# A change to a kernel

A Trainium2 kernel in raw Bass. Each change is traced through the code before it is run; then its result is given, and at the end why.

## The kernel

This version passes the check below. Parts that the changes do not touch are left out, as marked.

~~~python
from contextlib import ExitStack
import numpy as np
import concourse.bass as bass
from concourse import mybir
F32 = mybir.dt.float32
BF16 = mybir.dt.bfloat16
I32 = mybir.dt.int32
ALU = mybir.AluOpType
ACT = mybir.ActivationFunctionType
X = mybir.AxisListType.X
P = 128
D = 128
B, S, SC = 4, 256, 1601
TT = B * S // P
KT = (SC + P - 1) // P
SCP = KT * P
HEADS = 16
# ... lines 18 to 25 left out
VCOLS = 9
MAX_ROW = 96
FF3, RANK = 512, 32
def pipelined(eng, total, unroll, lag, step, peel=1):
    for v in range(min(peel, total // unroll)):
        for k in range(unroll):
            step(v, k)
    if total > unroll * peel:
        with eng.Fori(peel, total // unroll) as v:
            for k in range(unroll):
                step(v, k)
    for i in range(total, total + lag):
        step(i // unroll, i % unroll)
class Link:
    def __init__(self, eng, sem, per_step=0):
        self.eng, self.sem, self.per_step = eng, sem, per_step
        self.base, self.n = 0, 0
    def at(self, t):
# ... lines 44 to 48 left out
class Core:
    def __init__(self, nc, ctx, inp):
        self.nc, self.ctx, self.inp = nc, ctx, inp
# ... lines 52 to 55 left out
        self.ctxT = self.sb(ctx, "ctxT", [P, B, SCP], F32)
# ... lines 57 to 60 left out
        self.bank = [ctx.enter_context(nc.psum_tensor(f"bank{i}", [P, 512], F32)) for i in range(4)]
        self.wide = [ctx.enter_context(nc.psum_tensor(f"wide{i}", [P, 1024], F32)) for i in range(2)]
        self.bank += [w[:, 512 * i:512 * (i + 1)] for w in self.wide for i in range(2)]
    def sb(self, ctx, name, shape, dt):
        return ctx.enter_context(self.nc.sbuf_tensor(name, shape, dt))
    def sem(self, name):
        self.sems.append(self.nc.alloc_semaphore(name=name))
        return self.sems[-1]
# ... lines 69 to 72 left out
def start_stage(core):
    nc = core.nc
    loaded, made = core.sem("start_loaded"), core.sem("start_made")
    with nc.Block() as block:
        @block.sync
# ... lines 78 to 91 stand in the diff
    nc = core.nc
    loaded, affine_in = core.sem(name + "_loaded"), core.sem(name + "_affine_in")
    chain, dev_ready, dev_done = core.sem(name + "_chain"), core.sem(name + "_var"), core.sem(name + "_std")
    normed, turned, copied = core.sem(name + "_normed"), core.sem(name + "_turned"), core.sem(name + "_copied")
    with ExitStack() as ctx:
# ... lines 97 to 102 left out
        block = ctx.enter_context(nc.Block())
        @block.sync
        def _(sp):
            n = 0
            if affine:
                for i in range(2):
                    sp.dma_start(wb[:, i, :], affine[i].partition_broadcast(P)).then_inc(affine_in, 16)
            for tile, dram in loads:
                sp.dma_start(tile, dram).then_inc(loaded, 16)
                n += 1
            if n:
                sp.wait_ge(loaded, 16 * n)
        @block.scalar
        def _(act):
            act.wait_ge(dev_ready, 1)
            act.activation(std[:, :], var[:, :], ACT.Sqrt).then_inc(dev_done, 1)
            if dstT is not None:
                act.wait_ge(turned, 1)
                act.activation(dstT[:, 0:512], core.bank[0][:, :], ACT.Copy).then_inc(copied, 1)
        @block.tensor
        def _(pe):
            if dstT is not None:
                for t in range(TT):
                    pe.wait_ge(normed, t + 1)
                    ins = pe.transpose(core.bank[t // 4][:, (t % 4) * P:(t % 4 + 1) * P], dst[:, t, :], core.ident[:, :])
                    if t % 4 == 3:
                        ins.then_inc(turned, 1)
        @block.vector
        def _(dve):
# ... lines 132 to 154 left out
                    ins = dve.tensor_tensor(dst[:, t, :], dst[:, t, :], wb[:, 1, :], ALU.add)
                ins.then_inc(normed, 1)
            dve.wait_ge(normed, TT)
# ... lines 158 to 164 stand in the diff
    kts = cols // P
    ck = cols // 4 if from_ctx else 512
    n_ck = cols // ck
    groups = [(g, min(4, kts - g)) for g in range(0, kts, 4)]
    ng = len(groups)
    q_ready, q_evac = core.sem(name + "_q_ready"), core.sem(name + "_q_evac")
    k_ready, k_evac = core.sem(name + "_k_ready"), core.sem(name + "_k_evac")
    v_ready, v_evac = core.sem(name + "_v_ready"), core.sem(name + "_v_evac")
    ctx_in = [core.sem(f"{name}_ctx_in{i}") for i in range(2)]
# ... lines 174 to 179 stand in the diff
        ctxb = core.sb(ctx, name + "_ctxb", [P, 2, cols], F32) if from_ctx else None
        qf = core.sb(ctx, name + "_qf", [P, B * S], F32)
        qp = core.sb(ctx, name + "_qp", [P, 3, B * S], BF16)
        kf = core.sb(ctx, name + "_kf", [P, 2, cols], F32)
        kp = core.sb(ctx, name + "_kp", [P, 2, 3, cols], BF16)
# ... lines 185 to 190 stand in the diff
                def load(v, k):
                    if isinstance(v, int) and 2 * v + k >= nb:
                        return
                    if not isinstance(v, int) or v > 0:
# ... lines 195 to 202 stand in the diff
                    pool.dma_start(q_stack[:, j, i, :, :], qp[:, j, :]).then_inc(q_stored, 16)
            def store(v, k):
                b = 2 * v + k
                pool.wait_ge(part3, b + 1)
                for i in range(3):
                    pool.dma_start(k_parts[b, :, i, :, :], kp[:, k, i, :]).then_inc(k_stored[k], 16)
                pool.wait_ge(v_evac, ng * (b + 1))
                pool.wait_ge(ones_in, 1)
                pool.dma_start(v_rows[b, :, :, :], vb[:, k, :, :]).then_inc(v_stored[k], 16)
# ... lines 212 to 216 left out
            for k in range(min(nb, 2)):
                pool.wait_ge(k_stored[k], 48 * max(nb // 2, 1))
                pool.wait_ge(v_stored[k], 16 * max(nb // 2, 1))
# ... lines 220 to 247 left out
        def _(act):
            act.wait_ge(q_evac, 2)
            act.activation(qp[:, 0, :], qf[:, :], ACT.Copy).then_inc(qpart1, 1)
            act.wait_ge(qrest, 1)
            act.activation(qp[:, 1, :], qf[:, :], ACT.Copy).then_inc(qpart2, 1)
            def step(v, k):
# ... lines 254 to 257 left out
                for c in range(n_ck):
                    act.wait_ge(k_ready, n_ck * b + c + 1)
                    act.activation(kf[:, k, c * ck:(c + 1) * ck], kbank[c % 2][:, 0:ck], ACT.Identity,
                                   bias=bias[:, 1:2]).then_inc(k_evac, 1)
                act.wait_ge(k_evac, n_ck * (b + 1))
# ... lines 263 to 274 stand in the diff
                dve.wait_ge(q_ready, c + 1)
                dve.tensor_scalar(qf[:, c * 512:(c + 1) * 512], qbank[c][:, :], bias[:, 0:1], scale,
                                  ALU.add, ALU.mult).then_inc(q_evac, 1)
            dve.memset(vb[:, :, :, :].rearrange("p k h (t d) -> p (k h t) d", d=VCOLS)[:, :, 8:9], 1.0).then_inc(ones_in, 1)
# ... lines 279 to 284 left out
            def step(v, k):
                b = 2 * v + k
                first = isinstance(v, int) and v == 0
                for g, (kt, m) in enumerate(groups):
                    dve.wait_ge(v_ready, ng * b + g + 1)
                    if g == 0 and not first:
                        dve.wait_ge(v_stored[k], 16 * v)
                    out = vb[:, k, :, kt * VCOLS:(kt + m) * VCOLS].rearrange("p h (t d) -> p t h d", d=VCOLS)[:, :, :, 0:8]
                    src = vbank[g % 2][:, 0:m * P].rearrange("p (t h d) -> p t h d", t=m, h=HEADS)
                    for j in range(m):
                        ins = dve.tensor_copy(out[:, j], src[:, j])
# ... lines 296 to 308 stand in the diff
    tiles = 2 * units
    UN = 8
    RING = UN // 2
    EXP, TURN, RECIP, PV, OUT, ACC = 1, 3, 3, 4, 5, 6
# ... lines 313 to 315 left out
    ng = len(groups)
    col_tile = max(dh, 32)
    lanes = min(P // col_tile, kts)
    loaded = [core.sem(f"{name}_loaded{i}") for i in range(RING)]
    v_loaded = [core.sem(f"{name}_v_loaded{i}") for i in range(RING)]
# ... lines 321 to 325 left out
    s_bank, t_bank, u_bank, o_bank = core.bank[0:4], core.bank[4:6], core.bank[6], core.bank[7]
    with ExitStack() as ctx:
        sc = core.sb(ctx, name + "_sc", [P, 4, nk], F32)
        pr = core.sb(ctx, name + "_pr", [P, 4, kts * P], F32)
        prT = core.sb(ctx, name + "_prT", [P, 2, kts, P], F32)
# ... lines 331 to 335 left out
        block = ctx.enter_context(nc.Block())
# ... lines 337 to 340 left out
        def place(u):
            return (u // heads, u % heads) if heads > 1 else (u, 0)
# ... lines 343 to 346 left out
        def _(sp):
            def step(v, k):
                u = RING * v + k
                if not isinstance(v, int) or v > 0:
                    sp.wait_ge(scores_ready, nch * (2 * u - 6))
                load_operands(sp, *place(u), k, loaded[k])
                if not isinstance(v, int) or v > 0:
                    sp.wait_ge(pv_done, 2 * u - 6)
                load_values(sp, *place(u), k, v_loaded[k])
            pipelined(sp, units, RING, 0, step)
# ... lines 357 to 424 left out
        def _(act):
            copy = lambda out, src: act.activation(out, src, ACT.Copy)
            def step(v, k):
                if live(v, k, TURN):
                    copy_group(act, copy, v, k, 0)
                if live(v, k, EXP):
# ... lines 431 to 436 left out
                    act.activation(pr[:, slot, 0:nk], sc[:, slot, :], ACT.Exp, bias=nmx[:, slot:slot + 1],
                                   scale=1.0, accum_out=tot[:, slot:slot + 1]).then_inc(exp_done, 1)
# ... lines 439 to 443 left out
        def _(dve):
# ... lines 445 to 448 left out
            def maxima(v, k, cs):
                t = UN * v + k
                for c in cs:
                    at, w = chunks[c]
# ... lines 453 to 458 left out
            def step(v, k):
# ... lines 460 to 469 left out
                if live(v, k, OUT):
                    t = UN * v + k - OUT
                    dve.wait_ge(pv_done, t + 1)
                    dve.tensor_copy(u_sb[:, (k - OUT) % 2, :], u_bank[:, 0:P]).then_inc(u_out, 1)
# ... lines 474 to 481 left out
                if live(v, k, RECIP):
                    slot = (k - RECIP) % 4
# ... lines 484 to 490 stand in the diff
    peel = 2 if OUT + 1 >= ring else 1
    units, kts = B * HEADS, (nk + P - 1) // P
    if mask:
        w = (nk + 3) // 4
        pieces = [[(qt, c, min(w, nk - c))] for qt in range(2) for c in range(0, nk, w)]
    else:
        pieces = [[(0, 0, nk), (1, 0, nk)]]
    npc = len(pieces)
    groups = [(g, min(4, kts - g)) for g in range(0, kts, 4)]
    ng = len(groups)
# ... lines 501 to 508 stand in the diff
     u_out, wo_done, recip_done, acc_done, setup, passed) = (core.sem(f"{name}_{s}") for s in names)
    s_bank, u_bank, o_bank = core.bank[0:2], core.bank[2], core.bank[3]
    shared = ng > 1
    r_bank = o_bank if shared else core.bank[5]
    with ExitStack() as ctx:
        junk = core.sb(ctx, name + "_junk", [P, 2, nk], F32) if mask else None
        prT = core.sb(ctx, name + "_prT", [P, 2, kts, S], F32)
        mx = core.sb(ctx, name + "_mx", [P, 2, 2, npc // 2], F32) if mask else None
        nmx = core.sb(ctx, name + "_nmx", [P, 2, 2], F32)
        rest = core.sb(ctx, name + "_rest", [P, 2], F32)
# ... lines 519 to 521 left out
        u_sb = core.sb(ctx, name + "_u", [P, 2, S], F32)
        block = ctx.enter_context(nc.Block())
        def live(v, k, lag):
# ... lines 525 to 543 stand in the diff
                if not live(v, k, 0):
                    return
# ... lines 546 to 557 stand in the diff
                u, c = ring * v + k - EXP, (k - EXP) % ring
                bank = core.wide[(ng * (k - EXP) + g) % 2]
                kt, m = groups[g]
                if g == 0:
                    pe.wait_ge(rows_in, u + 1)
                if not (isinstance(v, int) and ng * u + g < 2):
                    pe.wait_ge(exp_done, ng * u + g - 1)
                for j in range(m):
                    at, keys = (kt + j) * P, min(P, nk - (kt + j) * P)
# ... lines 567 to 586 stand in the diff
            def step(v, k):
                for g in range(ng):
                    score_piece(v, k, per * g)
                    if live(v, k, EXP):
                        turned_group(v, k, g)
                    for n in range(1, per):
                        score_piece(v, k, per * g + n)
# ... lines 594 to 600 stand in the diff
                        pe.wait_ge(acc_done, 2 * u + 2)
                        for qt in range(2):
                            ins = pe.matmul(o_bank[:, qt * (D + 1):(qt + 1) * (D + 1)], u_sb[:, (k - OUT) % 2, qt * P:(qt + 1) * P],
                                            wo[:, h, :], start=True, stop=True)
                        ins.then_inc(wo_done, 1)
                    if g == r_at and live(v, k, ROWS):
                        u = ring * v + k - ROWS
                        pe.wait_ge(cut_done, u + 1)
                        if shared and live(v, k, OUT):
                            pe.wait_ge(acc_done, 2 * (ring * v + k - OUT) + 4)
                        if not first(v, k, ROWS, 1):
                            pe.wait_ge(rows_in, u)
# ... lines 613 to 618 left out
        def _(act):
            def step(v, k):
                if live(v, k, OUT):
                    u = ring * v + k - OUT
                    act.wait_ge(pv_done, u + 1)
                    if not first(v, k, OUT, 2):
                        act.wait_ge(wo_done, u - 1)
                    act.activation(u_sb[:, (k - OUT) % 2, :], u_bank[:, 0:S], ACT.Copy).then_inc(u_out, 1)
                for g, (kt, m) in enumerate(groups):
                    if live(v, k, EXP):
# ... lines 629 to 631 left out
                        if g == 0 and not first(v, k, EXP, 2):
                            act.wait_ge(pv_done, u - 1)
                        act.wait_ge(turned_ready, ng * u + g + 1)
                        keys = min(P, nk - kt * P)
                        bank = core.wide[(ng * (k - EXP) + g) % 2]
                        act.activation(prT[0:keys, (k - EXP) % 2, kt:kt + m, :],
                                       bank[0:keys, 0:m * S].rearrange("p (t q) -> p t q", q=S), ACT.Exp).then_inc(exp_done, 1)
# ... lines 639 to 646 stand in the diff
            def step(v, k):
                u, c = ring * v + k, k % 2
                chain = lambda ins, n: (ins.then_inc(cut, 1), pool.wait_ge(cut, 3 * u + n))
                pool.wait_ge(max_ready, u + 1)
                if not first(v, k, 0, 2):
                    pool.wait_ge(rows_ready, u - 1)
                chain(pool.tensor_tensor(parts[:, c, :, 0], nmx[:, c, :], zero[:, :], ALU.add), 1)
                chain(pool.tensor_tensor(rest[:, :], nmx[:, c, :], parts[:, c, :, 0], ALU.subtract), 2)
                chain(pool.tensor_tensor(parts[:, c, :, 1], rest[:, :], zero[:, :], ALU.add), 3)
                pool.tensor_tensor(parts[:, c, :, 2], rest[:, :], parts[:, c, :, 1], ALU.subtract).then_inc(cut_done, 1)
            pool.memset(zero[:, :], 0.0).then_inc(setup, 1)
            pool.wait_ge(setup, 2)
            pipelined(pool, units, ring, 0, step)
        @block.vector
        def _(dve):
            if kts * P > nk:
                dve.memset(prT[:, :, kts - 1, :], 0.0)
            dve.memset(u_bank[:, 0:S], 0.0).then_inc(setup, 1)
            dve.sem_inc(acc_done, 2)
            def maximum(v, k, n):
# ... lines 667 to 671 left out
                if mask:
                    (qt, at, w), = pieces[n]
                    dve.sem_inc(passed, 1)
                    dve.tensor_tensor_reduce(junk[:, qt, at:at + w], s_bank[bank][:, 0:w], mask(qt, at, w), 1.0, LOWEST,
                                             ALU.add, ALU.max, mx[:, k % 2, qt, n % (npc // 2):n % (npc // 2) + 1]).then_inc(scores_read, 1)
# ... lines 677 to 686 left out
            def step(v, k):
                for g in range(ng):
                    if live(v, k, 0):
                        for n in range(per * g, per * (g + 1)):
# ... lines 691 to 697 stand in the diff
                        dve.reciprocal(rtot[:, (k - OUT) % 2, :], outs[:, :, D]).then_inc(recip_done, 1)
                        dve.wait_ge(recip_done, u + 1)
                        for qt in range(2):
# ... lines 701 to 704 left out
def bias_stage(core, name, acc, bv, wo_t, bo):
    nc = core.nc
    spread, mixed, added = core.sem(name + "_spread"), core.sem(name + "_mixed"), core.sem(name + "_added")
    with ExitStack() as ctx:
        bvb = core.sb(ctx, name + "_bvb", [P, P], F32)
        row = core.sb(ctx, name + "_row", [P, D], F32)
        block = ctx.enter_context(nc.Block())
        @block.tensor
        def _(pe):
            pe.wait_ge(spread, 1)
            pe.matmul(core.bank[0][:, 0:D], bvb[:, :], wo_t, start=True, stop=True).then_inc(mixed, 1)
        @block.vector
        def _(dve):
            dve.tensor_scalar(bvb[:, :], core.ones[:, :], bv, None, ALU.mult).then_inc(spread, 1)
            dve.wait_ge(mixed, 1)
            dve.tensor_tensor(row[:, :], core.bank[0][:, 0:D], bo, ALU.add).then_inc(added, 1)
            dve.wait_ge(added, 1)
            dve.tensor_tensor(acc[:, :, :], acc[:, :, :], row[:, :].unsqueeze(1).broadcast_to([P, TT, D]),
                              ALU.add).then_inc(added, 1)
            dve.wait_ge(added, 2)
def wide_project_stage(core, name, heads, dh, wq_blocks, wk_blocks, bq, scale, wv, qk_parts, v_rows):
    nc = core.nc
    blocks = heads * dh // P
# ... lines 728 to 744 left out
        block = ctx.enter_context(nc.Block())
# ... lines 746 to 752 left out
        def _(sp):
            def load_weights(v, k):
                m = 2 * v + k
                if not isinstance(v, int) or v > 0:
                    sp.wait_ge(qk_ready, 2 * per * (m - 1))
                sp.dma_start(wqb[:, k, :], wq_blocks[m]).then_inc(w_in[k], 16)
                sp.dma_start(wkb[:, k, :, :], wk_blocks[m]).then_inc(w_in[k], 16)
            over_blocks(sp, load_weights)
            def load_ctx(v, k):
                b = 2 * v + k
                if not isinstance(v, int) or v > 0:
                    sp.wait_ge(v_ready, KT * nh * (b - 1))
                sp.dma_start(ctxb[:, k, :], core.inp["ctxT"][:, b, :]).then_inc(ctx_in[k], 16)
            pipelined(sp, B, 2, 0, load_ctx)
# ... lines 767 to 816 left out
        def _(act):
            def queries(v, k):
                m = 2 * v + k
                if not isinstance(v, int) or v > 0:
                    act.wait_ge(qk_stored[k], 16 * v)
                for j in range(per):
                    for c in range(2):
                        act.wait_ge(qk_ready, 2 * per * m + 2 * j + c + 1)
                        act.activation(qk[:, k, j, c * 512:(c + 1) * 512], qkbank[c][:, :], ACT.Copy).then_inc(qk_evac, 1)
            over_blocks(act, queries)
# ... lines 827 to 875 left out
        block = ctx.enter_context(nc.Block())
        g_bank, u_bank, t_bank, d_bank = core.bank[0:2], core.bank[2:4], core.bank[4:6], core.bank[6:8]
# ... lines 878 to 919 left out
            def step(v, k):
                t = 2 * v + k
                if live(v, k, 0):
                    act.wait_ge(gu_ready, t + 1)
                    if not early(v, k, 0, 2):
                        act.wait_ge(h_quantized, t - 1)
                    act.activation(gs[:, k, :], g_bank[k][:, :], ACT.Silu, scale=fgu[:, 0, bass.ts(t, 1)]).then_inc(silu_done, 1)
                if live(v, k, 1):
                    j = 1 - k
                    act.wait_ge(h_turned, t)
                    if not early(v, k, 1, 2):
                        act.wait_ge(down_ready, t - 2)
                    act.activation(hT[:, j, :], tb[j][:, 0:FF0], ACT.Copy).then_inc(h_ready, 1)
# ... lines 933 to 999 left out
        block = ctx.enter_context(nc.Block())
# ... lines 1001 to 1006 left out
        def _(sp):
            def step(v, k):
                e = 2 * v + k
                if not isinstance(v, int) or v > 0:
                    sp.wait_ge(down_ready, 2 * (e - 1))
                sp.dma_start(w1b[:, k, :], w1[e]).then_inc(w_in[k], 16)
                sp.dma_start(w2b[:, k, :, :], w2[e]).then_inc(w_in[k], 16)
            pipelined(sp, EXPERTS, 2, 0, step)
# ... lines 1015 to 1042 left out
        def _(act):
            def step(v, k):
                i = 4 * v + k
                for c in range(4):
                    act.wait_ge(up_ready, 4 * i + c + 1)
                    if c == 0 and not early(v, k, 0, 2):
                        act.wait_ge(down_ready, i - 1)
                    act.activation(hid[:, k % 2, c, :], up_bank[c][:, :], ACT.Gelu_apprx_tanh).then_inc(gelu_done, 1)
            pipelined(act, steps, 4, 0, step)
# ... lines 1052 to 1064 left out
            def step(v, k):
                if live(v, k, 1):
                    i = 4 * v + k
                    j = (k - 1) % 4
                    e = 2 * v + (k - 1) // 2
                    dve.wait_ge(down_ready, i)
                    for q in range(4):
                        t = 4 * (j % 2) + q
                        tile = y[:, t, :]
                        if not early(v, k, 1, 2):
                            dve.wait_ge(added, 4 * (i - 3) + q + 1)
                        dve.scalar_tensor_tensor(tile, down_bank[j % 2][:, q * D:(q + 1) * D], lg[:, t, bass.ts(e, 1)],
                                                 tile, ALU.mult, ALU.add).then_inc(added, 1)
# ... lines 1078 to 1090 left out
        sb = lambda n, shape, dt: core.sb(ctx, "ffn2_" + n, shape, dt)
# ... lines 1092 to 1102 left out
        col = sb("col", [P, 1], F32)
# ... lines 1104 to 1111 left out
        block = ctx.enter_context(nc.Block())
        bank = core.bank
# ... lines 1114 to 1221 left out
def ffn3_stage(core, u1, v1, b1, u2, v2, b2):
# ... lines 1223 to 1226 left out
    with ExitStack() as ctx:
# ... lines 1228 to 1230 left out
        block = ctx.enter_context(nc.Block())
        bank = core.bank
# ... lines 1233 to 1256 left out
        def _(act):
            for c in range(2):
                for i in range(NC):
                    act.wait_ge(h_ready, NC * c + i + 1)
                    act.activation(hT[:, c, i, :], bank[2 + i][:, :], ACT.Gelu_apprx_tanh, bias=b1[:, i:i + 1]).then_inc(gelu_done, 1)
        @block.vector
        def _(dve):
            for c in range(2):
                dve.wait_ge(p_ready, c + 1)
                dve.tensor_copy(pT[:, half(c)], bank[c][0:RANK, :]).then_inc(p_out, 1)
            dve.tensor_tensor(core.x[:, :, :], core.x[:, :, :], b2.unsqueeze(1).broadcast_to([P, TT, D]), ALU.add).then_inc(biased, 1)
            for c in range(2):
                dve.wait_ge(q_ready, c + 1)
                dve.tensor_copy(qT[:, half(c)], bank[c][0:RANK, :]).then_inc(q_out, 1)
            dve.wait_ge(biased, 1)
            for c in range(2):
                dve.wait_ge(o_ready, c + 1)
                dve.tensor_tensor(core.x[:, 4 * c:4 * c + 4, :], core.x[:, 4 * c:4 * c + 4, :],
                                  bank[6 + c][:, :].rearrange("p (t d) -> p t d", d=D), ALU.add).then_inc(added, 1)
        @block.sync
        def _(sp):
            out = core.inp["out"].rearrange("(t p) d -> p t d", p=P)
            for c in range(2):
# ... lines 1280 to 1286 stand in the diff
    kts = (nk + P - 1) // P
# ... lines 1288 to 1330 stand in the diff
    per = heads // blocks
    qk = nc.dram_tensor(name + "_qk", (blocks, P, per, B * S), F32, kind="Internal").ap()
    v_rows = nc.dram_tensor(name + "_v_rows", (B, P, heads, KT * dh), F32, kind="Internal").ap()
    wide_project_stage(core, name + "_proj", heads, dh, wq_blocks, wk_blocks, bq, float(dh) ** -0.5, wv, qk, v_rows)
    with ExitStack() as ctx:
        qs = core.sb(ctx, name + "_qs", [P, 4, S], F32)
        vs = core.sb(ctx, name + "_vs", [P, 4, KT, dh], F32)
        def load(sp, b, h, k, sem):
            m, j = (h // per, h % per) if per > 1 else (h, 0)
            sp.dma_start(qs[:, k, :], qk[m, :, j, bass.ds(b * S, S)]).then_inc(sem, 16)
        def load_values(sp, b, h, k, sem):
            sp.dma_start(vs[:, k, :, :], v_rows[b, :, h, :].rearrange("p (t d) -> p t d", d=dh)).then_inc(sem, 16)
# ... lines 1343 to 1350 left out
        def _(dve):
            dve.memset(tile, 0.0).then_inc(done, 1)
            dve.wait_ge(done, 1)
LIMIT = 8
def build(nc, inp):
    with ExitStack() as top:
        core = Core(nc, top, inp)
        start_stage(core)
        def finish():
            done = core.sem("early_out")
            with nc.Block() as block:
                @block.sync
                def _(sp):
                    sp.dma_start(inp["out"].rearrange("(t p) d -> p t d", p=P), core.x[:, :, :]).then_inc(done, 16)
                    sp.wait_ge(done, 16)
        with ExitStack() as ctx:
            sb = lambda n, shape, dt=F32: core.sb(ctx, n, shape, dt)
            w, worep, wot = sb("a0_w", [P, 3, D]), sb("a0_worep", [P, HEADS, D + 1]), sb("a0_wot", [P, D])
            cols, bo = sb("a0_cols", [P, 3]), sb("a0_bo", [P, D])
            mask = sb("a0_mask", [P, 2, SC])
# ... lines 1371 to 1375 left out
            with nc.Block() as block:
                @block.vector
                def _(dve):
# ... lines 1379 to 1385 stand in the diff
        with ExitStack() as ctx:
            w = core.sb(ctx, "f0_w", [P, 3, FF0], F32)
            layernorm_stage(core, "ln0f", core.x, core.xn, loads=[(w[:, :, :], inp["f0_w"])])
# ... lines 1389 to 1392 left out
        with ExitStack() as ctx:
            sb = lambda n, shape, dt=F32: core.sb(ctx, n, shape, dt)
            wv, wot, cols, bo = sb("a1_wv", [P, D]), sb("a1_wot", [P, 1, D]), sb("a1_cols", [P, 2]), sb("a1_bo", [P, D])
# ... lines 1396 to 1406 left out
        with ExitStack() as ctx:
# ... lines 1408 to 1410 left out
            with ExitStack() as inner:
                sbi = lambda n, shape, dt=F32: core.sb(inner, n, shape, dt)
                w, worep, zeros = sbi("m1_w", [P, 3, D]), sbi("m1_worep", [P, HEADS, D + 1]), sbi("m1_zeros", [P, 512])
# ... lines 1414 to 1420 stand in the diff
                (gw[:, :], inp["e1_gw"]), (gb[:, :], inp["e1_gb"].partition_broadcast(P)),
                (rank[:, :], inp["rank"].partition_broadcast(P))])
            moe_stage(core, y, core.xnT, inp["e1_w1"], inp["e1_w2"], gw[:, :], gb[:, :], rank[:, :])
# ... lines 1424 to 1426 left out
        with ExitStack() as ctx:
            sb = lambda n, shape, dt=F32: core.sb(ctx, n, shape, dt)
            wv, worep, zeros = sb("a2_wv", [P, 1024]), sb("a2_worep", [P, HEADS, D]), sb("a2_zeros", [P, 512])
# ... lines 1430 to 1448 left out
        with ExitStack() as ctx:
            sb = lambda n, shape, dt=F32: core.sb(ctx, n, shape, dt)
            w, worep, wot = sb("a3_w", [P, 3, D]), sb("a3_worep", [P, HEADS, D + 1]), sb("a3_wot", [P, D])
            cols, bo = sb("a3_cols", [P, 3]), sb("a3_bo", [P, D])
            mask, maskT = sb("a3_mask", [P, 2, SC]), sb("a3_maskT", [P, KT, S], BF16)
            with ExitStack() as inner:
# ... lines 1455 to 1462 left out
                with nc.Block() as block:
                    @block.vector
                    def _(dve):
                        dve.tensor_scalar(mask[:, :, :], seen[:, :, :], 0.0, MASKED, ALU.is_equal,
                                          ALU.mult).then_inc(scaled3, 1)
                        dve.tensor_scalar(maskT[:, :, :], seenT[:, :, :], 0.0, MASKED, ALU.is_equal,
# ... lines 1469 to 1475 stand in the diff
            return finish()
        with ExitStack() as ctx:
# ... lines 1478 to 1484 left out
def lay_out(inputs):
    g = {k: np.asarray(v) for k, v in inputs.items()}
    a = {"x": g["x"].reshape(B * S, D), "ident": np.eye(P, dtype=np.float32)}
    ctxT = np.zeros((P, B, SCP), np.float32)
# ... lines 1489 to 1545 left out
    inp = {n: nc.dram_tensor("in_" + n, a.shape, mybir.dt.from_np(a.dtype), kind="ExternalInput").ap()
           for n, a in arrays.items()}
# ... lines 1548 to 1551 left out
~~~

## The check

Each version is built for the chip and then run in the instruction-level simulator with its race detector on. The run must end, and the outputs must be finite and agree with the reference within bounds. A version can fail by a data race, a semaphore race, a deadlock, NaN or inf, wrong values, a read of memory that it has not written, or a refusal by the build. The simulator fills memory that was never written with NaN and refuses most reads of bytes that still belong to an earlier tile.

## Change 1, to the kernel above

~~~diff
--- before.py
+++ after.py
@@ -78,14 +78,12 @@
         def _(sp):
             sp.dma_start(core.x[:, :, :], core.inp["x"].rearrange("(t p) d -> p t d", p=P)).then_inc(loaded, 16)
             sp.dma_start(core.ident[:, :], core.inp["ident"]).then_inc(loaded, 16)
-            for b in range(B):
-                sp.dma_start(core.ctxT[:, b, :], core.inp["ctxT"][:, b, :]).then_inc(loaded, 16)
-            sp.wait_ge(loaded, 16 * (2 + B))
+            sp.wait_ge(loaded, 16 * 2)
         @block.vector
         def _(dve):
             dve.memset(core.ones[:, :], 1.0)
             dve.memset(core.eps[:, :], LN_EPS)
-            dve.wait_ge(loaded, 16 * (2 + B))
+            dve.wait_ge(loaded, 16 * 2)
             dve.tensor_copy(core.identb[:, :], core.ident[:, :]).then_inc(made, 1)
             dve.wait_ge(made, 1)
 def layernorm_stage(core, name, src, dst, dstT=None, affine=None, loads=()):
@@ -158,7 +156,7 @@
             if dstT is not None:
                 dve.wait_ge(turned, 2)
                 dve.tensor_copy(dstT[:, 512:1024], core.bank[1][:, :]).then_inc(copied, 1)
-def split_project_stage(core, name, w, bias, scale, from_ctx, k_parts, q_stack, v_rows):
+def split_project_stage(core, name, w, bias, scale, from_ctx, k_parts, q_stack, v_rows, clear, late_loads):
     nc = core.nc
     cols = SCP if from_ctx else B * S
     nb = B if from_ctx else 1
@@ -174,6 +172,7 @@
     part1, rest, part2, part3 = (core.sem(name + s) for s in ("_part1", "_rest", "_part2", "_part3"))
     qpart1, qrest, qpart2, qpart3 = (core.sem(name + s) for s in ("_qpart1", "_qrest", "_qpart2", "_qpart3"))
     q_stored, ones_in = core.sem(name + "_q_stored"), core.sem(name + "_ones_in")
+    cleared, late = core.sem(name + "_cleared"), core.sem(name + "_late")
     k_stored = [core.sem(f"{name}_k_stored{i}") for i in range(2)]
     v_stored = [core.sem(f"{name}_v_stored{i}") for i in range(2)]
     with ExitStack() as ctx:
@@ -185,6 +184,18 @@
         vb = core.sb(ctx, name + "_vb", [P, 2, HEADS, kts * VCOLS], F32)
         block = ctx.enter_context(nc.Block())
         kbank, vbank, qbank = core.bank[0:2], core.bank[2:4], core.bank[4:6]
+        def a_batch_behind(eng, step, later):
+            if nb == 1:
+                step(0, 0)
+                later(0, 0)
+                return
+            def both(v, k):
+                n = 2 * v + k if isinstance(v, int) else None
+                if n is None or n < nb:
+                    step(v, k)
+                if n is None or n > 0:
+                    later(v - 1 + k, 1 - k)
+            pipelined(eng, nb, 2, 1, both)
         @block.sync
         def _(sp):
             if from_ctx:
@@ -195,8 +206,13 @@
                         sp.wait_ge(v_ready, ng * (2 * v + k - 1))
                     sp.dma_start(ctxb[:, k, :], core.inp["ctxT"][:, 2 * v + k, :]).then_inc(ctx_in[k], 16)
                 pipelined(sp, nb, 2, 0, load)
+            for tile, dram in late_loads:
+                sp.dma_start(tile, dram).then_inc(late, 16)
+            if late_loads:
+                sp.wait_ge(late, 16 * len(late_loads))
         @block.gpsimd
         def _(pool):
+            clear(pool, cleared)
             pool.wait_ge(qpart3, 1)
             for j in range(3):
                 for i in range(3):
@@ -263,12 +279,10 @@
                 if not first:
                     act.wait_ge(k_stored[k], 48 * v)
                 act.activation(kp[:, k, 0, :], kf[:, k, :], ACT.Copy).then_inc(part1, 1)
-                act.wait_ge(rest, b + 1)
+            def second(v, k):
+                act.wait_ge(rest, 2 * v + k + 1)
                 act.activation(kp[:, k, 1, :], kf[:, k, :], ACT.Copy).then_inc(part2, 1)
-            if nb == 1:
-                step(0, 0)
-            else:
-                pipelined(act, nb, 2, 0, step)
+            a_batch_behind(act, step, second)
         @block.vector
         def _(dve):
             for c in range(2):
@@ -296,13 +310,12 @@
                     ins.then_inc(v_evac, 1)
                 dve.wait_ge(part1, b + 1)
                 dve.tensor_tensor(kf[:, k, :], kf[:, k, :], kp[:, k, 0, :], ALU.subtract).then_inc(rest, 1)
+            def third(v, k):
+                b = 2 * v + k
                 dve.wait_ge(part2, b + 1)
                 dve.wait_ge(rest, b + 1)
                 dve.tensor_tensor(kp[:, k, 2, :], kf[:, k, :], kp[:, k, 1, :], ALU.subtract).then_inc(part3, 1)
-            if nb == 1:
-                step(0, 0)
-            else:
-                pipelined(dve, nb, 2, 0, step)
+            a_batch_behind(dve, step, third)
 def attention_stage(core, name, acc, wo, heads, dh, nk, load_operands, dmas, load_values, scores_rhs, lhs, vtile, mask):
     nc = core.nc
     units, kts = B * heads, (nk + P - 1) // P
@@ -484,7 +497,7 @@
                     dve.wait_ge(exp_done, UN * v + k - RECIP + 1)
                     dve.reciprocal(rtot[:, slot:slot + 1], tot[:, slot:slot + 1]).then_inc(recip_done, 1)
             pipelined(dve, tiles, UN, ACC, step)
-def turned_attention_stage(core, name, acc, wo, nk, ring, lags, load_operands, dmas, load_values, ks, qs, qx, vs, mask,
+def turned_attention_stage(core, name, acc, wo, nk, ring, share, lags, load_operands, dmas, load_values, ks, qs, qx, vs, mask,
                            maskT):
     nc = core.nc
     ROWS, EXP, PV, OUT = lags
@@ -501,8 +514,8 @@
     lanes = min(4, kts)
     per = npc // ng
     o_at, r_at = min(1, ng - 1), min(2, ng - 1)
-    loaded = [core.sem(f"{name}_loaded{i}") for i in range(ring)]
-    v_loaded = [core.sem(f"{name}_v_loaded{i}") for i in range(ring)]
+    loaded = [core.sem(f"{name}_loaded{i}") for i in range(ring // share)]
+    v_loaded = [core.sem(f"{name}_v_loaded{i}") for i in range(ring // share)]
     names = ("scores_ready", "scores_read", "max_ready", "cut", "cut_done", "rows_ready", "rows_in", "turned_ready",
              "exp_done", "pv_done", "u_out", "wo_done", "recip_done", "acc_done", "setup", "passed")
     (scores_ready, scores_read, max_ready, cut, cut_done, rows_ready, rows_in, turned_ready, exp_done, pv_done,
@@ -525,19 +538,22 @@
             return not isinstance(v, int) or 0 <= ring * v + k - lag < units
         def first(v, k, lag, n):
             return isinstance(v, int) and ring * v + k - lag < n
-        def place(u):
-            return u // HEADS, u % HEADS
+        def place(v, k, lag):
+            u = ring * v + k - lag
+            if share == 1:
+                return u // HEADS, u % HEADS
+            return (k - lag) % B, ring // B * v + (k - lag) // B
         @block.sync
         def _(sp):
             def step(v, k):
-                u = ring * v + k
+                u = ring * v + share * k
                 if not isinstance(v, int) or v > 0:
-                    sp.wait_ge(turned_ready, ng * (u - ring + 1))
-                load_operands(sp, *place(u), k, loaded[k])
+                    sp.wait_ge(turned_ready, ng * (u - ring + share))
+                load_operands(sp, *place(v, share * k, 0), k, loaded[k])
                 if not isinstance(v, int) or v > 0:
-                    sp.wait_ge(pv_done, u - ring + 1)
-                load_values(sp, *place(u), k, v_loaded[k])
-            pipelined(sp, units, ring, 0, step)
+                    sp.wait_ge(pv_done, u - ring + share)
+                load_values(sp, *place(v, share * k, 0), k, v_loaded[k])
+            pipelined(sp, units // share, ring // share, 0, step)
         @block.tensor
         def _(pe):
             def score_piece(v, k, n):
@@ -546,12 +562,12 @@
                 t = npc * (ring * v + k) + n
                 bank = (npc * k + n) % 2
                 if n == 0:
-                    pe.wait_ge(loaded[k], 16 * dmas * (v + 1))
+                    pe.wait_ge(loaded[k // share], 16 * dmas * (v + 1))
                 if not (isinstance(v, int) and t < 2):
                     pe.wait_ge(scores_read if mask else max_ready, t - 1)
                 for qt, at, w in pieces[n]:
                     col = qt * nk if len(pieces[n]) > 1 else 0
-                    ins = pe.matmul(s_bank[bank][:, col:col + w], qs[:, k, qt * P:(qt + 1) * P], ks[:, k, at:at + w],
+                    ins = pe.matmul(s_bank[bank][:, col:col + w], qs(k, qt), ks(k, at, w),
                                     start=True, stop=True)
                 ins.then_inc(scores_ready, 1)
             def turned_group(v, k, g):
@@ -567,20 +583,20 @@
                     out = bank[0:keys, j * S:(j + 1) * S]
                     if mask:
                         pe.matmul(out, core.identb[:, 0:keys], maskT(kt + j), start=True, stop=False)
-                    ins = pe.matmul(out, ks[:, c, at:at + keys], qx[:, c, :], start=not mask, stop=True)
+                    ins = pe.matmul(out, ks(c, at, keys), qx(c), start=not mask, stop=True)
                 ins.then_inc(turned_ready, 1)
             def value_group(v, k, g):
                 u, c = ring * v + k - PV, (k - PV) % ring
                 kt, m = groups[g]
                 if g == 0:
                     pe.wait_ge(setup, 2)
-                    pe.wait_ge(v_loaded[c], 16 * (v + (k - PV) // ring + 1))
+                    pe.wait_ge(v_loaded[c // share], 16 * (v + (k - PV) // ring + 1))
                     if not first(v, k, PV, 1):
                         pe.wait_ge(u_out, u)
                 pe.wait_ge(exp_done, ng * u + g + 1)
                 for i in range(kt, kt + m):
                     j = i % lanes
-                    ins = pe.matmul(u_bank[j * 32:j * 32 + VCOLS, 0:S], vs[:, c, i, :], prT[:, (k - PV) % 2, i, :],
+                    ins = pe.matmul(u_bank[j * 32:j * 32 + VCOLS, 0:S], vs(c, i), prT[:, (k - PV) % 2, i, :],
                                     start=(i < lanes), stop=(i >= kts - lanes))
                 if g == ng - 1:
                     ins.then_inc(pv_done, 1)
@@ -594,7 +610,7 @@
                     if live(v, k, PV):
                         value_group(v, k, g)
                     if g == o_at and live(v, k, OUT):
-                        u, (_, h) = ring * v + k - OUT, place(ring * v + k - OUT)
+                        u, (_, h) = ring * v + k - OUT, place(v, k, OUT)
                         pe.wait_ge(u_out, u + 1)
                         if shared and (live(v, k, ROWS + 1)):
                             pe.wait_ge(rows_in, ring * v + k - ROWS)
@@ -639,8 +655,8 @@
                     if g == r_at and live(v, k, ROWS):
                         u, c = ring * v + k - ROWS, (k - ROWS) % ring
                         act.wait_ge(rows_ready, u + 1)
-                        act.wait_ge(loaded[c], 16 * dmas * (v + (k - ROWS) // ring + 1))
-                        act.activation(qx[MAX_ROW:MAX_ROW + 3, c, :], r_bank[MAX_ROW:MAX_ROW + 3, 0:S], ACT.Copy).then_inc(rows_in, 1)
+                        act.wait_ge(loaded[c // share], 16 * dmas * (v + (k - ROWS) // ring + 1))
+                        act.activation(qx(c)[MAX_ROW:MAX_ROW + 3], r_bank[MAX_ROW:MAX_ROW + 3, 0:S], ACT.Copy).then_inc(rows_in, 1)
             pipelined(act, units, ring, OUT, step, peel)
         @block.gpsimd
         def _(pool):
@@ -691,7 +707,7 @@
                             maximum(v, k, n)
                     if g == o_at and live(v, k, OUT):
                         u = ring * v + k - OUT
-                        b, _ = place(u)
+                        b, _ = place(v, k, OUT)
                         dve.wait_ge(wo_done, u + 1)
                         dve.wait_ge(acc_done, 2 * u + 2)
                         outs = o_bank[:, 0:2 * (D + 1)].rearrange("p (t c) -> p t c", t=2)
@@ -1280,7 +1296,7 @@
                 sp.wait_ge(added, c + 1)
                 sp.dma_start(out[:, 4 * c:4 * c + 4, :], core.x[:, 4 * c:4 * c + 4, :]).then_inc(stored, 16)
             sp.wait_ge(stored, 32)
-def small_head_layer(core, name, acc, mask_tile, maskT, from_ctx, qkv_w, worep, qk_bias, v_bias, wo_t, bo):
+def small_head_layer(core, name, acc, mask_tile, turned, from_ctx, qkv_w, worep, qk_bias, v_bias, wo_t, bo, late_loads=()):
     nc = core.nc
     nb, cols = (B, SCP) if from_ctx else (1, B * S)
     nk = SC if from_ctx else S
@@ -1288,43 +1304,46 @@
     k_parts = nc.dram_tensor(name + "_k_parts", (nb, HEADS, 3, 8, cols), BF16, kind="Internal").ap()
     q_stack = nc.dram_tensor(name + "_q_stack", (HEADS, 3, 3, 8, B * S), BF16, kind="Internal").ap()
     v_rows = nc.dram_tensor(name + "_v_rows", (nb, P, HEADS, cols // P * VCOLS), F32, kind="Internal").ap()
-    split_project_stage(core, name + "_proj", qkv_w, qk_bias, 8.0 ** -0.5, from_ctx, k_parts, q_stack, v_rows)
-    if v_bias is not None:
-        bias_stage(core, name + "_bias", acc, v_bias, wo_t, bo)
     STACK = 72
+    share = 1 if from_ctx else B
     ring = 4 if from_ctx else 8
+    slots = ring // share
     with ExitStack() as ctx:
-        ks = core.sb(ctx, name + "_ks", [P, ring, nk], BF16)
-        qs = core.sb(ctx, name + "_qs", [P, ring, S], BF16)
-        qx = core.sb(ctx, name + "_qx", [P, ring, S], BF16)
-        vs = core.sb(ctx, name + "_vs", [P, ring, kts, VCOLS], F32)
-        clear = core.sem(name + "_cleared")
-        with nc.Block() as block:
-            @block.vector
-            def _(dve):
-                dve.memset(ks[:, :, :], 0.0).then_inc(clear, 1)
-                dve.memset(qs[:, :, :], 0.0).then_inc(clear, 1)
-                dve.memset(qx[:, :, :], 0.0).then_inc(clear, 1)
-                dve.wait_ge(clear, 3)
-                dve.memset(ks[MAX_ROW:MAX_ROW + 3, :, :], 1.0).then_inc(clear, 1)
-                dve.wait_ge(clear, 4)
+        ks = core.sb(ctx, name + "_ks", [P, slots, share * nk], BF16)
+        qs = core.sb(ctx, name + "_qs", [P, slots, share * S], BF16)
+        qx = core.sb(ctx, name + "_qx", [P, slots, share * S], BF16)
+        vs = core.sb(ctx, name + "_vs", [P, slots, share * kts, VCOLS], F32)
+        def clear(pool, sem):
+            blocks = [(ks[64:MAX_ROW, :, :], 0.0), (ks[MAX_ROW:P, :, :], 1.0), (qs[64:P, :, :], 0.0), (qx[64:P, :, :], 0.0)]
+            for n, (block, value) in enumerate(blocks):
+                pool.memset(block, value).then_inc(sem, 1)
+                pool.wait_ge(sem, n + 1)
+        split_project_stage(core, name + "_proj", qkv_w, qk_bias, 8.0 ** -0.5, from_ctx, k_parts, q_stack, v_rows,
+                            clear, late_loads)
+        if v_bias is not None:
+            bias_stage(core, name + "_bias", acc, v_bias, wo_t, bo)
         def load(sp, b, h, k, sem):
-            keys = k_parts[b, h, :, :, 0:nk] if from_ctx else k_parts[0, h, :, :, bass.ds(b * S, S)]
-            sp.dma_start(ks[0:STACK, k, :], keys.rearrange("i d c -> (i d) c").unsqueeze(0).broadcast_to([3, 24, nk])).then_inc(sem, 16)
-            for tile in (qs, qx)[:1 if old else 2]:
-                sp.dma_start(tile[0:STACK, k, :], q_stack[h, :, :, :, bass.ds(b * S, S)].rearrange("j i d c -> (j i d) c")).then_inc(sem, 16)
+            keys = k_parts[b, h, :, :, 0:nk] if from_ctx else k_parts[0, h, :, :, :]
+            queries = q_stack[h, :, :, :, bass.ds(b * S, S)] if from_ctx else q_stack[h, :, :, :, :]
+            sp.dma_start(ks[0:STACK, k, :], keys.rearrange("i d c -> (i d) c").unsqueeze(0).broadcast_to([3, 24, share * nk])).then_inc(sem, 16)
+            for tile in (qs,) if turned is None else (qs, qx):
+                sp.dma_start(tile[0:STACK, k, :], queries.rearrange("j i d c -> (j i d) c")).then_inc(sem, 16)
         def load_values(sp, b, h, k, sem):
-            values = (v_rows[b, :, h, :] if from_ctx else v_rows[0, :, h, bass.ds(b * kts * VCOLS, kts * VCOLS)])
+            values = v_rows[b, :, h, :] if from_ctx else v_rows[0, :, h, :]
             sp.dma_start(vs[:, k, :, :], values.rearrange("p (t d) -> p t d", d=VCOLS)).then_inc(sem, 16)
-        old = mask_tile is not None and maskT is None
-        if old:
+        if turned is None:
             attention_stage(core, name + "_attn", acc, worep[:, :, 0:D], HEADS, 8, nk, load, 2, load_values,
                             lambda k, b, at, w: ks[:, k, at:at + w],
                             lambda k, qt: qs[:, k, qt * P:(qt + 1) * P],
                             lambda k, kt: vs[:, k, kt, 0:8], mask_tile)
         else:
-            turned_attention_stage(core, name + "_attn", acc, worep, nk, ring, (1, 2, 3, 4) if from_ctx else (3, 4, 5, 6),
-                                   load, 3, load_values, ks, qs, qx, vs, mask_tile, maskT)
+            def cut(tile, k, n, start, size):
+                return tile[:, k // share, k % share * n + start:k % share * n + start + size]
+            turned_attention_stage(core, name + "_attn", acc, worep, nk, ring, share,
+                                   (1, 2, 3, 4) if from_ctx else (3, 4, 5, 6), load, 3, load_values,
+                                   lambda k, start, size: cut(ks, k, nk, start, size),
+                                   lambda k, qt: cut(qs, k, S, qt * P, P), lambda k: cut(qx, k, S, 0, S),
+                                   lambda k, kt: vs[:, k // share, k % share * kts + kt, :], mask_tile, turned[0])
 def wide_head_layer(core, name, acc, heads, dh, wq_blocks, wk_blocks, bq, wv, worep, zeros):
     nc = core.nc
     blocks = heads * dh // P
@@ -1379,7 +1398,8 @@
                     dve.tensor_scalar(mask[:, :, :], mask[:, :, :], -1e9, None, ALU.mult).then_inc(scaled, 1)
                     dve.wait_ge(scaled, 1)
             small_head_layer(core, "a0", core.x, lambda qt, at, n: mask[:, qt, at:at + n], None, True,
-                             w, worep, cols, cols[:, 2:3], wot[:, :], bo[:, :])
+                             w, worep, cols, cols[:, 2:3], wot[:, :], bo[:, :],
+                             late_loads=[(core.ctxT[:, b, :], inp["ctxT"][:, b, :]) for b in range(B)])
         core.end_layer()
         if LIMIT == 1:
             return finish()
@@ -1414,7 +1434,7 @@
                 layernorm_stage(core, "ln1s", y, core.xn, core.xnT, affine=(inp["ln1_w"], inp["ln1_b"]), loads=[
                     (w[:, :, :], inp["m1_w"]), (worep[:, :, :], inp["m1_worep"])])
                 zero_mask_stage(core, "m1_zeroed", zeros[:, :])
-                small_head_layer(core, "m1", y, None, None, False,
+                small_head_layer(core, "m1", y, None, (None,), False,
                                  w, worep, zeros, None, None, None)
             gw, gb, rank = sb("e1_gw", [P, EXPERTS]), sb("e1_gb", [P, EXPERTS]), sb("e1_rank", [P, EXPERTS])
             layernorm_stage(core, "ln1e", y, core.xn, core.xnT, affine=(inp["ln2_w"], inp["ln2_b"]), loads=[
@@ -1469,7 +1489,7 @@
                                           ALU.mult).then_inc(scaled3, 1)
                         dve.wait_ge(scaled3, 2)
             small_head_layer(core, "a3", core.x, lambda qt, at, n: mask[:, qt, at:at + n],
-                             lambda kt: maskT[:, kt, :], True,
+                             (lambda kt: maskT[:, kt, :],), True,
                              w, worep, cols, cols[:, 2:3], wot[:, :], bo[:, :])
         core.end_layer()
         if LIMIT == 7:
~~~

### Trace

1. Hunks in order.
 - `start_stage`: the ctxT loads go; `loaded` waits drop from 96 to 32.
 - `split_project_stage`: new arguments `clear` and `late_loads`, new semaphores `cleared` and `late`, a helper `a_batch_behind`, and ACT and DVE steps split into `step` plus `second`/`third` (kf, kp, `part1`, `rest`, `part2`, `part3`).
 - `turned_attention_stage`: `share` units per load, `loaded`/`v_loaded` sized `ring // share`, `place` rewritten, ks/qs/qx/vs become callables.
 - `small_head_layer`: slot tiles are allocated before the projection, Pool memsets replace the DVE block, load shapes change, `turned` replaces `maskT`.
 - Call sites a0, m1 and a3.

2. Start and late loads. `core.ctxT` is now written in a0 by `sp.dma_start(tile, dram).then_inc(late, 16)`, four times, closed by `wait_ge(late, 64)`. Does a0 read it sooner? The printed a0 projection load fills `ctxb` from `core.inp["ctxT"]`, not from the SBUF tile. The PE lines are left out, but `ctxb` exists for that purpose. Later layers come after this block's wait. `ident` and `x` are both covered by 32.

3. `a_batch_behind`, nb=4, unroll 2, lag 1.
 - v=0,k=0: n=0, step(0,0) only. v=0,k=1: step(0,1), later(0,0).
 - Loop v=1: k=0 gives step batch 2, later(0,1)=batch 1; k=1 gives step batch 3, later(1,0)=batch 2.
 - Tail i=4: v=2,k=0, n=4, so no step, later(1,1)=batch 3.
 - All four batches get both halves once. For nb=1 both run directly.

4. Can ACT and DVE block each other? ACT order: S0 S1 second0 S2 second1 S3 second2 second3. DVE order: S0 S1 third0 S2 third1 S3 third2 third3. S0 and S1 on DVE need `part1` 1 and 2, raised by ACT S0 and S1. second0 needs `rest` ≥ 1, from DVE S0. third0 needs `part2` ≥ 1. ACT S2 waits `k_stored[0]` ≥ 48, which Pool raises after `part3` ≥ 1, from third0; that precedes DVE S2. No cycle arises from the printed waits.

5. Is kf[:,0] overwritten by S2 before third0 has read it? The guard at the head of ACT's `step` lies in left-out lines. The third part also reads kf, and the printed `k_stored` wait follows the kf write, so with third0 now behind DVE S1 the code needs a guard on the previous use of the slot. A guard of `part3` ≥ b−1 gives 1 at b=2, satisfied by third0; a stronger value cannot be read here. kp[:,k,1] at batch 2 is written by ACT after its own `k_stored` wait. kp[:,k,2] follows `part2`, which descends from that wait. The in-place subtract finishes before `second` by `rest`. Each of these semaphores is raised by one engine; the Trainium skill states strict FIFO for ACT and DVE, and waits on the producer's count cover the reads.

6. The Pool memsets. Blocks are ks[64:96]=0, ks[96:128]=1, qs[64:128]=0, qx[64:128]=0, each followed by `wait_ge(sem, n+1)`, SBUF only, starts 64 and 96. Rows 0 to 71 come from the loads: `ks[0:STACK...]`, qs likewise. So are all contracted rows written? 0–71 loaded, 72–127 cleared: yes. Rows 99–127 of ks are now 1 instead of 0, and meet zeros in qs and qx; rows 96–98 of qx get the max parts, as before. For a0, qx rows 0–71 stay unwritten, but attention there reads only qs. The loads overwrite rows 64–71 in a later block.

7. Space in a0. Projection: ctxb 13312, qf 4096, qp 6144, kf 13312, kp 19968, vb 14976, total 71808 bytes. Slots: ks 12808, qs 2048, qx 2048, vs 1872, total 18776. Layer tiles: about 23.6 KB. Core: ctxT 26624 plus x, xn, xnT of 4096 each and small ones. That is about 155 KB, and a3 adds 6656 for maskT, far below 208 KiB.

8. m1 indexing: share=4, ring=8, slots=2, nk=256, kts=2. `pipelined(sp, 16, 2, 0, step)`: u = 8v+4k, place(v,4k,0) gives head 2v+k. Keys [24,1024] broadcast to 72 rows match ks[0:72,k,:] of 1024; queries [72,1024] match; values 72 columns match 8×9. Unit k reads slot k//4 at offset (k%4)·256, batch k%4. vs uses k%4·2+kt, the token tile of that batch. With lag 6, v=1,k=0: u=2, place gives −6%4=2 and 2−2=0: batch 2, head 0, correct. Tail v=8,k=5: u=63, −1%4=3, head 16−1=15, correct.

9. m1 slot reuse. SP for u=8 waits `turned_ready` ≥ ng·(8−8+4)=4, ng=1: units 0–3 turned, whose scores precede them on PE. PE iteration 8 waits `loaded[0]` ≥ 96; unit 3 turns at iteration 7 with EXP=4, so the load can be issued. Then SP waits `pv_done` ≥ 4: unit 3's PV is at iteration 8, after the score that is already fed. For u=12 SP waits turned 8, reached at iteration 11. Middle trip u=16: turned 12 at iteration 15, and `pv_done` 8 was met at iteration 12. Last group u=60 waits turned 56 at iteration 59. No cycle.

10. Could a `loaded` wait be met by the wrong load? Unit u waits 48·(v+1); the next load of that slot waits until all four units have turned, and ACT's `loaded[c // share]` wait precedes that turn through `rows_in`. Values behave alike through `pv_done`. Qx rows 96–98 are rewritten by ACT only after the new load, itself after the old turns.

11. Batch order in `acc`. Consecutive units now touch different batches; PE and DVE still wait `acc_done` ≥ 2u+2, so same-tile additions lie four units apart and are ordered. `b` is now a Python integer in m1; the accumulating lines are left out. In a3 share=1, so u−ring+1 and the old `place` formula return unchanged. `cut` yields the same slices.

12. Remaining calls: a0 passes None and takes `attention_stage` with two DMAs; m1's `(None,)` sends qx loading and three DMAs; a3 passes `turned[0]`. All agree with `dmas`.

13. Weighing: nothing printed breaks. The riskiest access is the kf slot rewritten while the deferred third part may still read it, guarded in left-out lines, with the printed chain `part3` → store → `k_stored` ≥ 48 showing third0 precedes DVE S2. The four-unit m1 load is closed by `ng * (u - ring + share)`. The forecast is a pass.

Verdict before the run: it passes the check (chance of passing: 83 in 100).

### Result

The version passed the check.

## Why change 1 passed

A near version failed with a data race:

~~~text
RaceCondition: Serialization hazard (Pool instruction with Q7 core 0 writing SBUF partitions 96-111 then Pool instruction with Q7 core 2 writing SBUF partitions 96-111): the earlier instruction is Pool instruction #6 and engine Pool is only synchronized with Pool instructions through #4 when the current instruction issues; two Q7 cores both reading, or both writing, the same 16 SBUF partitions at the same time can corrupt data and hang the Pool engine (seen on trn2 hardware). Make the Pool engine wait for the earlier instruction's completion before it issues the current one.
Earlier instruction:
[cut]
~~~

From that version to this one (the hunks that bear on the fault; 3 others are left out):

~~~diff
--- before.py
+++ after.py
@@ -201,6 +213,5 @@
         @block.gpsimd
         def _(pool):
-            count = clear(pool, cleared)
-            pool.wait_ge(cleared, count)
+            clear(pool, cleared)
             pool.wait_ge(qpart3, 1)
             for j in range(3):
@@ -1307,9 +1315,8 @@
         vs = core.sb(ctx, name + "_vs", [P, slots, share * kts, VCOLS], F32)
         def clear(pool, sem):
-            pool.memset(ks[64:MAX_ROW, :, :], 0.0).then_inc(sem, 1)
-            pool.memset(ks[MAX_ROW:P, :, :], 1.0).then_inc(sem, 1)
-            pool.memset(qs[64:P, :, :], 0.0).then_inc(sem, 1)
-            pool.memset(qx[64:P, :, :], 0.0).then_inc(sem, 1)
-            return 4
+            blocks = [(ks[64:MAX_ROW, :, :], 0.0), (ks[MAX_ROW:P, :, :], 1.0), (qs[64:P, :, :], 0.0), (qx[64:P, :, :], 0.0)]
+            for n, (block, value) in enumerate(blocks):
+                pool.memset(block, value).then_inc(sem, 1)
+                pool.wait_ge(sem, n + 1)
         split_project_stage(core, name + "_proj", qkv_w, qk_bias, 8.0 ** -0.5, from_ctx, k_parts, q_stack, v_rows,
                             clear, late_loads)
~~~

The easiest place to break was the new clearing on Pool. The four memsets do not all start at the same partition: `ks[64:MAX_ROW, :, :]` at 64, `ks[MAX_ROW:P, :, :]` at 96, `qs[64:P, :, :]` and `qx[64:P, :, :]` at 64. The message states the rule: two Q7 cores must not both write the same 16 SBUF partitions at once. Counted from the operand's start, partitions 96-111 belong to core 0 of the memset that starts at 96 and to core 2 of a memset that starts at 64.

The near version issued all four memsets and waited only afterwards, with `pool.wait_ge(cleared, count)`. Its message names core 0, then core 2, on 96-111, with Pool synchronized only through #4 while the earlier instruction is #6. The pair is likely the memset of ones and the `qs` memset; the instruction listing is cut.

Here `pool.wait_ge(sem, n + 1)` follows every memset. `sem` rises by 1 each time, so the waits of 1, 2, 3 and 4 each need the memset just issued to be complete before the next one issues. The GPSIMD page likewise says that consecutive Pool instructions are no barrier between cores. Three other hunks between the two versions are left out, so what they change cannot be read here.

On a chip. No chip run of this version is shown, and a pass in the simulator leaves that open.

The trace in hindsight. Step 6 touched the deciding place: it quoted the per-memset `wait_ge(sem, n+1)` but checked only which rows are filled, never the Q7 cores that the starts 64 and 96 put on 96-111. Step 13 then named the kf slot as riskiest, so the real risk was passed over.

One false step, 6: "For a0, qx rows 0–71 stay unwritten" is wrong for rows 64–71, which the memset of `qx[64:P, :, :]` fills; only rows 0–63 stay unwritten there, and since a0's attention reads only `qs` the conclusion stands.

Steps 2, 5 and 11 leaned on left-out lines: the PE reads of `ctxb`, the guard of kf and the accumulation. The pass settles those doubts for the simulator. Step 7's space sum rested partly on sizes not printed; the build accepted it.

To carry over. When a change moves several memsets to Pool, list each operand's start partition, and where two starts put different Q7 cores on the same 16 partitions, look for a completion wait between those instructions.
